# A change to a kernel

A Trainium2 kernel in raw Bass. Each change is traced through the code before it is run; then its result is given, and at the end why.

## The inputs

From the reference program:

~~~python
kernel_name = 'mk_adaln_attn_ffn_d1_seqx_r4_608ff7'
~~~

The reference program's inputs, by name, type and shape:

~~~text
x: float32 [64, 64, 512]
itok_B_0_7: int32 [64]
itok_B_0_6: int32 [64]
L0_cond_weights: float32 [8, 64, 64]
L0_attn_Wq: float32 [512, 2048]
L0_attn_Wk: float32 [512, 2048]
L0_attn_Wv: float32 [512, 2048]
L0_attn_Wb: float32 [512, 16]
L0_attn_bb: float32 [16]
L0_attn_Wg: float32 [512, 2048]
L0_attn_Wo: float32 [2048, 512]
L0_attn_qconv_w: float32 [2048, 4]
L0_attn_qconv_b: float32 [2048]
L0_attn_kconv_w: float32 [2048, 4]
L0_attn_kconv_b: float32 [2048]
L0_attn_qn_w: float32 [128]
L0_attn_qn_b: float32 [128]
L0_attn_kn_w: float32 [128]
L0_attn_kn_b: float32 [128]
L0_cond2_W: float32 [512, 512]
L0_cond2_A: float32 [8, 16, 512]
L0_cond2_Bm: float32 [8, 512, 16]
L0_cond2_scalings: float32 [8]
L0_ffn_weight: float32 [512, 512]
L0_ffn_bias: float32 [512]
~~~

## The kernel

This version passes the check below. Parts that the changes do not touch are left out, as marked.

~~~python
from contextlib import ExitStack
import concourse.bass as bass
from concourse import mybir
F32 = mybir.dt.float32
F32R = mybir.dt.float32r
BF16 = mybir.dt.bfloat16
I32 = mybir.dt.int32
ALU = mybir.AluOpType
ACT = mybir.ActivationFunctionType
AX = mybir.AxisListType
P = 128
LN_EPS = 1e-5
FFN_EPS = 1e-8
QB = 127.0
ROUND = 1.5 * 2.0**23
SLOT_TILES = {
    0: ([("z", 0, None, 0), ("o", -1, 2, 0)], [("o", -1, 2, 1), ("bt", 0, None, 0)]),
    1: ([("o", -1, 2, 2)], [("o", -1, 2, 3)]),
# ... lines 19 to 47 stand in the diff
    B, L, D = x.shape
    H = Wb.shape[1]
    DK = Wq.shape[1] // H
    KC = D // P
    TOK = B * L
    GROUP = 512
    GROUPS = TOK // GROUP
    HT = GROUP // P
    ROWS = GROUP // L
    SET = 4
    SETS = H // SET
    UNITS = GROUPS * H
    HALF = GROUP // 2
    HROWS = ROWS // 2
# ... lines 62 to 68 stand in the diff
    w_heads = {n: w.rearrange("(k p) (h c) -> h p k c", p=P, c=P) for n, w in (("q", Wq), ("k", Wk), ("g", Wg))}
    wv_parts = Wv.rearrange("(k p) (s c) -> s k p c", p=P, s=SETS)
    wo_rows = Wo.rearrange("(h p) d -> h p d", p=P)
    keep_rows = nc.dram_tensor("keep_rows", [H, TOK], F32).ap()
    parts = {n: nc.dram_tensor(f"parts_{n}", [H, P, 2, 512], F32).ap() for n in "qkgvo"}
    parts_w2 = nc.dram_tensor("parts_w2", [KC, P, 2, 512], F32).ap()
    gamma_row = nc.dram_tensor("gamma_row", [D], F32).ap()
    with ExitStack() as ctx:
        def sb(name, shape, dt=F32):
# ... lines 78 to 83 left out
        w_big = {n: sb(f"w{n}", [P, 2, KC, D], F32R) for n in "ov"}
# ... lines 85 to 87 left out
        acc = sb("acc", [P, 2, HT, D])
# ... lines 89 to 91 left out
        c_ = {n: sb(f"c_{n}", [P, C_RING, GROUP]) for n in "qk"}
        sq = {n: sb(f"sq_{n}", [P, 2, GROUP]) for n in "qk"}
        rstd = sb("rstd", [P, GROUP])
        r_parts = sb("r_parts", [P, GROUP], F32R)
        keep = sb("keep", [P, 2, HALF])
        decay = sb("decay", [P, HALF])
# ... lines 98 to 107 stand in the diff
        xam_hi, xam_lo = sb("xam_hi", [P, HALF], F32R), sb("xam_lo", [P, HALF], F32R)
        x2_hi, x2_lo = sb("x2_hi", [P, KC, HALF], F32R), sb("x2_lo", [P, KC, HALF], F32R)
        wb = sb("wb", [P, 2 * KC * H + P - H], F32R)
        ident = sb("ident", [P, P])
        ident_bf = sb("ident_bf", [P, P], BF16)
# ... lines 113 to 116 left out
        conv = sb("conv", [P, 2, H, 5])
        ln = {"q": sb("ln_q", [P, 3]), "k": sb("ln_k", [P, 3])}
        bb_col = sb("bb_col", [H, 1])
        ad_scale = sb("ad_scale", [P, B])
# ... lines 121 to 126 left out
        st = sb("st", [P, 12, HT])
        pj_a, pj_b = bank("pj_a"), bank("pj_b")
        cen = {"q": bank("cen_q"), "k": bank("cen_k")}
        var = bank("var")
        m0 = bank("m0")
# ... lines 132 to 146 stand in the diff
            tap0_q tap0_k tap_q tap_k silu_q silu_k shi_q shi_k slo_q slo_k gated
            sq_q sq_k cc_q cc_k seed newton_a newton_b rr r_hi r_split n_q n_k aff_q aff_k
            scanned og_odd oghi oglo ht_hi beta_done keep_done x2_hi xam_mul xam_hi xam_lo ssq absmax small
            row_seed qa qb quant biased scaled""".split()
# ... lines 151 to 160 stand in the diff
            if 0 <= U - 3 < UNITS:
                ring_order.append(("pv", U - 3, 0))
        ring_no = {t: n for n, t in enumerate(ring_order)}
        def ring_bank(kind, n, t):
            return ring[ring_no[kind, n, t] % 2]
        def made(kind, n, t=0):
            no = ring_no[kind, n, t]
            return S[f"ring_mm{no % 2}"], no // 2 + 1
        def taken(kind, n, t=0):
            no = ring_no[kind, n, t]
            return S[f"ring_free{no % 2}"], no // 2 + 1
        def made_sem(kind, n, t=0):
            return made(kind, n, t)[0]
        def taken_sem(kind, n, t=0):
            return taken(kind, n, t)[0]
        def split_blocks(U):
            if U < 0:
                return [("q", 0), ("k", 0), ("g", 0)]
            own = [(n, U + 1) for n in "qkg"] if U + 1 < H else []
            return own[:1] + SPLIT_PARTS.get(U, []) + own[1:]
        split_order = [b for U in range(-1, H + 3) for b in split_blocks(U)]
        split_no = {b: n for n, b in enumerate(split_order)}
# ... lines 183 to 186 left out
        def block_both(name, n):
            if name in "qkg":
                return w_both[name][:].rearrange("p t k c -> p t (k c)").bitcast(F32)
            return w_big[name][:, :, n % 4, :].bitcast(F32)
        def block_src(name, n):
            if name in "qkg":
# ... lines 193 to 199 stand in the diff
        def rows8(ap):
            return ap.rearrange("p (b t) -> p b t", t=L)
        def even_odd(ap, b):
            return ap.rearrange("p (i b t) -> p b i t", b=2, t=L)[:, b]
        ctx.enter_context(nc.allow_non_contiguous_dma(reason="small columns, loaded once"))
        block = ctx.enter_context(nc.Block())
        @block.sync
# ... lines 207 to 221 stand in the diff
                if g:
                    sp.wait_ge(*made("cond", g - 1, HT - 1))
                for b in range(ROWS):
                    subj = sp.value_load(subj_row[0:1, bass.ds(g * ROWS + b, 1)], min_val=0, max_val=cond_w.shape[0] - 1)
                    at = L * (b % 2)
# ... lines 227 to 249 left out
            def load_o(s, part):
                if part == 0:
                    if s % SETS:
                        sp.wait_ge(*made("o", s - 1, HT - 1))
                    else:
# ... lines 255 to 260 stand in the diff
                    if g == 0:
# ... lines 262 to 311 stand in the diff
                if first or U < H + 3:
# ... lines 313 to 322 stand in the diff
                if 0 <= U - 1 < UNITS:
# ... lines 324 to 331 stand in the diff
                    sp.dma_start(bias_b, ffn_b.rearrange("(o d) -> o d", o=1).broadcast_to([P, D])).then_inc(S["rows_in"], 16)
                if h == 8 and 1 <= g < GROUPS:
                    for part in range(SET):
# ... lines 335 to 351 stand in the diff
            G = nc.gpsimd
            pool.memset(ident[:], 0.0).then_inc(S["setup_pool"], 1)
            pool.memset(cond_pair[:], 0.0).then_inc(S["setup_pool"], 1)
            pool.memset(wb[:].bitcast(F32), 0.0).then_inc(S["setup_pool"], 1)
# ... lines 356 to 373 left out
                G.tensor_tensor(lo, raw_slot(name, no), hi.bitcast(F32), ALU.subtract).then_inc(S["w_split"], 1)
# ... lines 375 to 388 left out
            def add_bias(g, t):
                if g == 0 and t == 0:
                    pool.wait_ge(S["rows_in"], 32)
                pool.wait_ge(*made("x2", g, t))
                a = acc[:, g % 2, t, :]
                G.tensor_tensor(a, a, bias_b, ALU.add).then_inc(S["biased"], 1)
            for b in split_blocks(-1):
                split_lo(b)
            for U in range(SLOTS):
# ... lines 398 to 408 left out
                for b in blocks:
                    if b[0] in "kg":
# ... lines 411 to 418 stand in the diff
            V = nc.vector
            count = [0]
            def step(ins):
                count[0] += 1
                ins.then_inc(S["setup_dve"], 1)
                dve.wait_ge(S["setup_dve"], count[0])
# ... lines 425 to 436 left out
            for j in range(4):
                step(V.tensor_scalar(pick[:, j, :], ones, signs[:, j, :], 0.0, ALU.mult, ALU.add))
            dve.wait_ge(S["wb_in"], 16)
# ... lines 440 to 485 stand in the diff
                                ring_bank("cond", g, t)[:].rearrange("p (k c) -> p k c", k=KC),
                                ht_hi[:, :, t * P:(t + 1) * P].bitcast(F32), ALU.subtract).then_inc(taken_sem("cond", g, t), 1)
            def keep_row(g):
# ... lines 489 to 496 stand in the diff
                dve.wait_ge(*made("bt", g))
                V.tensor_copy(beta_tok[:].rearrange("p i h -> p (i h)"), ring_bank("bt", g, 0)[:, 0:HT * H]
                              ).then_inc(taken_sem("bt", g), 1)
# ... lines 500 to 516 left out
                V.tensor_tensor(x2_lo[:, :, cols], ring_bank("x2", g, t)[:].rearrange("p (k c) -> p k c", k=KC),
                                x2_hi[:, :, cols].bitcast(F32), ALU.subtract).then_inc(taken_sem("x2", g, t), 1)
# ... lines 519 to 522 left out
                V.tensor_tensor(rows8(xam[:]), rows8(ring_bank("xa", g, i)[:, 0:HALF]), sc.broadcast_to([P, HROWS, L]),
                                ALU.mult).then_inc(taken_sem("xa", g, i), 1)
# ... lines 525 to 555 left out
            def quantize(g, t):
                no = HT * g + t + 1
                a = hb[:, t % 2, :]
                V.tensor_scalar(a, a, st[:, 7, t:t + 1], QB, ALU.mult, ALU.min).then_inc(S["qa"], 1)
                dve.wait_ge(S["qa"], no)
                V.tensor_scalar(a, a, -QB, ROUND, ALU.max, ALU.add).then_inc(S["qb"], 1)
# ... lines 562 to 569 stand in the diff
                dve.wait_ge(*made("f", g, t))
                if g == 0 and t == 0:
                    dve.wait_ge(S["rows_in"], 32)
# ... lines 573 to 576 left out
                a = acc[:, g % 2, t, :]
                V.tensor_tensor(a, a, bank_[:], ALU.add).then_inc(taken_sem("f", g, t), 1)
            def take(U, at):
# ... lines 580 to 585 stand in the diff
                        beta_columns(n)
                    elif kind == "v":
# ... lines 588 to 653 left out
            for U in range(SLOTS):
# ... lines 655 to 675 left out
                if 0 <= U - 3 < UNITS:
                    gate_out(U - 3)
# ... lines 678 to 686 stand in the diff
                act.wait_ge(S[f"raw_in{no % RAW_SLOTS}"], 16 * (no // RAW_SLOTS + 1))
                if name in "qkg":
                    if n:
                        act.wait_ge(S[f"proj_{name}"], n)
                        act.wait_ge(S[f"saved_{name}"], 16 * n)
                else:
                    if n >= SET:
                        act.wait_ge(*made(name, n // SET - 1, HT - 1))
                        act.wait_ge(S[f"saved_{name}"], 16 * (n // SET * SET))
                    elif name == "o":
                        act.wait_ge(S["w2_out"], 64)
                A.activation(block_tile(name, n)[0], raw_slot(name, no), ACT.Identity).then_inc(S["w_hi_done"], 1)
# ... lines 699 to 703 left out
            def beta_rows(g):
                act.wait_ge(*made("z", g))
# ... lines 706 to 713 stand in the diff
                if t > 1:
                    act.wait_ge(*made("h", g, t - 2))
                elif g:
                    act.wait_ge(*made("h", g - 1, t + 2))
# ... lines 718 to 720 left out
            def dense_out(g, t):
                bank_ = ring_bank("h", g, t)
                act.wait_ge(*made("h", g, t))
                if t > 1:
                    act.wait_ge(S["quant"], HT * g + t - 1)
# ... lines 726 to 734 stand in the diff
            def row_seed(g, p):
                pair = slice(2 * p, 2 * p + 2)
                act.wait_ge(S["small"], SMALL * (PAIRS * g + p) + 1)
                A.activation(st[:, 3, pair], st[:, 2, pair], ACT.Abs_reciprocal_sqrt).then_inc(S["row_seed"], 1)
            def turned(g, t):
# ... lines 740 to 753 stand in the diff
                        x2_high(n, t)
                    elif kind == "h":
# ... lines 756 to 789 left out
            def gate(u):
# ... lines 791 to 793 left out
                A.activation(gt[:, u % GT_RING, :], pj["g"][:], ACT.Silu).then_inc(S["gated"], 1)
            def gated_hi(u):
                act.wait_ge(*taken("pv", u))
                act.wait_ge(S["og_odd"], u + 1)
# ... lines 798 to 807 stand in the diff
                    squares("q", U - 1)
# ... lines 809 to 842 left out
        def _(pe):
            T = nc.tensor
            def three(psum, pairs, start=True, stop=True):
                last = None
                for n, (lh, ll, rh, rl) in enumerate(pairs):
                    for m, (a, b) in enumerate(((lh, rh), (lh, rl), (ll, rh))):
# ... lines 849 to 878 stand in the diff
                    pe.wait_ge(S[f"ring_free{no % 2}"], no // 2)
# ... lines 880 to 888 left out
            def make_z(g):
                pe.wait_ge(*taken("cond", g, HT - 1))
                free_bank("z", g)
                three(ring_bank("z", g, 0)[:], [(wb[:, 2 * H * k:2 * H * k + P], wb[:, 2 * H * k + H:2 * H * k + H + P],
                                                 ht_hi[:, k, :], ht_lo[:, k, :]) for k in range(KC)]
                      ).then_inc(made_sem("z", g), 1)
            def make_beta_columns(g):
# ... lines 896 to 902 stand in the diff
                if t == 0:
                    if s < SETS:
                        pe.wait_ge(S["w_split"], split_no["v", s * SET + 3] + 1)
# ... lines 906 to 923 left out
            def turn_x2(g, t):
                pe.wait_ge(*taken("o", SETS * g + SETS - 1, t))
                free_bank("x2", g, t)
                for k in range(KC):
                    mm = T.transpose(ring_bank("x2", g, t)[:, k * P:(k + 1) * P], acc[:, g % 2, t, k * P:(k + 1) * P], ident[:])
                mm.then_inc(made_sem("x2", g, t), 1)
            def adapter_down(g, i):
                pe.wait_ge(*taken("x2", g, 2 * i + 1))
                free_bank("xa", g, i)
# ... lines 933 to 944 stand in the diff
            def turn_xq(g, t):
                pe.wait_ge(S["quant"], HT * g + t + 1)
                free_bank("xqt", g, t)
                for k in range(KC):
                    mm = T.transpose(ring_bank("xqt", g, t)[:].bitcast(BF16)[:, k * P:(k + 1) * P],
                                     xq[:, t % 2, k * P:(k + 1) * P], ident_bf[:])
                mm.then_inc(made_sem("xqt", g, t), 1)
            def ffn(g, t):
                pe.wait_ge(*taken("xqt", g, t))
                free_bank("f", g, t)
                for k in range(KC):
# ... lines 956 to 965 stand in the diff
                        make_beta_columns(n)
                    elif kind == "v":
# ... lines 968 to 1035 left out
            def attend(u):
# ... lines 1037 to 1040 left out
                for b in range(ROWS):
                    at, cols = L * (b % 2), slice(b // 2 * L, (b // 2 + 1) * L)
                    mm = T.matmul((ring_bank("pv", u, 0), m0)[b % 2][:, cols], v[at:at + L, s % 2, b // 2, j * P:(j + 1) * P],
                                  decay[at:at + L, cols], start=True, stop=True)
# ... lines 1045 to 1050 stand in the diff
                    project("k", U)
                if U % 2 == 0 and 2 <= U <= UNITS:
# ... lines 1053 to 1090 left out
~~~

## The check

Each version is built for the chip and then run in the instruction-level simulator with its race detector on. The run must end, and the outputs must be finite and agree with the reference within bounds. A version can fail by a data race, a semaphore race, a deadlock, NaN or inf, wrong values, a read of memory that it has not written, or a refusal by the build. The simulator fills memory that was never written with NaN and refuses most reads of bytes that still belong to an earlier tile. The race detector takes semaphore waits and drains, with what follows from them, as order. Queue order serves between TensorE's matmuls and transposes, except in the row-tile case below; on another engine it does not order a compute instruction's write after an earlier compute instruction's read, whatever the distance. It also counts as data races, when nothing orders them, two engines on one PSUM bank and 32-partition quadrant, reads included; two matmuls from different row tiles of one tiling mode into one bank and quadrant; and two Pool instructions in which different Q7 cores both read or both write the same 16 partitions, the cores being counted from each operand's start partition. A wait on an engine's compute instruction covers its earlier compute instructions. Most reads of SBUF or PSUM bytes last written under another tensor's name are refused, padding included.

## Change 1, to the kernel above

~~~diff
--- before.py
+++ after.py
@@ -19,29 +19,52 @@
     2: ([("v", 0, 0, 0)], [("v", 0, 0, 1)]),
     3: ([("v", 0, 0, 2), ("v", 0, 0, 3)], [("o", -1, 3, 0)]),
     4: ([("o", -1, 3, 1)], [("o", -1, 3, 2), ("o", -1, 3, 3)]),
-    5: ([("x2", -1, None, 0), ("v", 0, 1, 0), ("x2", -1, None, 1)], [("xa", -1, None, 0), ("v", 0, 1, 1)]),
-    6: ([("h", -1, None, 0)], [("x2", -1, None, 2), ("h", -1, None, 1), ("x2", -1, None, 3)]),
-    7: ([("v", 0, 1, 2), ("small", -1, None, 0), ("xa", -1, None, 1)],
-        [("v", 0, 1, 3), ("quant", -1, None, 0), ("quant", -1, None, 1), ("h", -1, None, 2)]),
-    8: ([("xqt", -1, None, 0), ("xqt", -1, None, 1), ("h", -1, None, 3)],
-        [("f", -1, None, 0), ("f", -1, None, 1), ("small", -1, None, 1)]),
-    9: ([("o", 0, 0, 0), ("o", 0, 0, 1), ("quant", -1, None, 2), ("quant", -1, None, 3)],
-        [("xqt", -1, None, 2), ("o", 0, 0, 2), ("xqt", -1, None, 3), ("o", 0, 0, 3)]),
-    10: ([("f", -1, None, 2), ("v", 0, 2, 0)], [("f", -1, None, 3), ("v", 0, 2, 1)]),
-    11: ([("v", 0, 2, 2)], [("v", 0, 2, 3)]),
+    5: ([("v", 0, 1, 0), ("x2", -1, None, 0)], [("v", 0, 1, 1), ("x2", -1, None, 1)]),
+    6: ([("v", 0, 1, 2), ("xa", -1, None, 0)], [("h", -1, None, 0), ("x2", -1, None, 2)]),
+    7: ([("h", -1, None, 1), ("x2", -1, None, 3), ("v", 0, 1, 3)],
+        [("small", -1, None, 0), ("xa", -1, None, 1), ("quant", -1, None, 0), ("quant", -1, None, 1)]),
+    8: ([("h", -1, None, 2), ("h", -1, None, 3), ("xqt", -1, None, 0)], [("xqt", -1, None, 1), ("small", -1, None, 1)]),
+    9: ([("o", 0, 0, 0), ("f", -1, None, 0), ("quant", -1, None, 2), ("quant", -1, None, 3), ("o", 0, 0, 1)],
+        [("o", 0, 0, 2), ("f", -1, None, 1), ("o", 0, 0, 3)]),
+    10: ([("v", 0, 2, 0), ("xqt", -1, None, 2)], [("v", 0, 2, 1), ("xqt", -1, None, 3)]),
+    11: ([("v", 0, 2, 2), ("f", -1, None, 2)], [("v", 0, 2, 3), ("f", -1, None, 3)]),
     12: ([("o", 0, 1, 0)], [("o", 0, 1, 1)]),
     13: ([("o", 0, 1, 2)], [("o", 0, 1, 3)]),
     14: ([("v", 0, 3, 0)], [("v", 0, 3, 1)]),
     15: ([("v", 0, 3, 2), ("v", 0, 3, 3)],
          [("cond", 1, None, 0), ("cond", 1, None, 1), ("cond", 1, None, 2), ("cond", 1, None, 3)]),
 }
-NO_BANK = ("small", "quant")
+FIRST_TILES = {
+    0: ([], [("ad", 0, None, 0)]),
+    1: ([("sa", 0, None, 0)], [("sb", 0, None, 0)]),
+    2: ([], [("sw", 0, None, 0)]),
+    3: ([], [("sw", 0, None, 1), ("gam", 0, None, 0)]),
+    4: ([("sw", 0, None, 2)], [("sw", 0, None, 3)]),
+    5: ([("st", 0, None, 0)], [("st", 0, None, 1)]),
+    6: ([("st", 0, None, 2)], [("st", 0, None, 3)]),
+}
+LAST_TILES = {
+    13: ([("o", 0, 1, 2)], [("o", 0, 1, 3), ("v", 0, 3, 0)]),
+    14: ([("v", 0, 3, 1)], [("v", 0, 3, 2), ("v", 0, 3, 3)]),
+    15: ([], [("o", 0, 2, 0), ("o", 0, 2, 1), ("o", 0, 2, 2)]),
+}
+END_TILES = {
+    0: ([("o", -1, 2, 3)], []),
+    3: ([("o", -1, 3, 0), ("o", -1, 3, 1), ("x2", -1, None, 0), ("o", -1, 3, 2), ("x2", -1, None, 1), ("o", -1, 3, 3)],
+        [("xa", -1, None, 0), ("h", -1, None, 0), ("x2", -1, None, 2), ("h", -1, None, 1), ("x2", -1, None, 3),
+         ("small", -1, None, 0), ("xa", -1, None, 1), ("quant", -1, None, 0), ("quant", -1, None, 1), ("h", -1, None, 2),
+         ("xqt", -1, None, 0), ("h", -1, None, 3), ("f", -1, None, 0), ("xqt", -1, None, 1), ("small", -1, None, 1),
+         ("f", -1, None, 1), ("quant", -1, None, 2), ("quant", -1, None, 3), ("xqt", -1, None, 2), ("f", -1, None, 2),
+         ("xqt", -1, None, 3), ("f", -1, None, 3)]),
+}
+NO_BANK = ("small", "quant", "ad", "gam")
 SPLIT_PARTS = {0: [("v", 0), ("v", 1)], 1: [("v", 2), ("v", 3)], 3: [("v", 4), ("v", 5)], 4: [("v", 6), ("v", 7)],
-               5: [("o", 0), ("o", 1)], 6: [("o", 2), ("o", 3)], 8: [("v", 8), ("v", 9)], 9: [("v", 10), ("v", 11)],
+               6: [("o", 0), ("o", 1)], 7: [("o", 2), ("o", 3)], 8: [("v", 8), ("v", 9)], 9: [("v", 10), ("v", 11)],
                10: [("o", 4), ("o", 5)], 11: [("o", 6), ("o", 7)], 12: [("v", 12), ("v", 13)], 13: [("v", 14), ("v", 15)],
                14: [("o", 8), ("o", 9)], 15: [("o", 10), ("o", 11)],
                18: [("o", 12), ("o", 13), ("o", 14), ("o", 15)]}
-RAW_SLOTS = 2
+RAW_SLOTS = 4
+SAVE_LAG = 3
 OG_RING, GT_RING, C_RING = 6, 4, 3
 def adaln_attn_ffn(nc, x, subjects, adapters, cond_w, Wq, Wk, Wv, Wb, bb, Wg, Wo, qconv_w, qconv_b,
                    kconv_w, kconv_b, qn_w, qn_b, kn_w, kn_b, W2, A2, B2, scalings, ffn_w, ffn_b, out):
@@ -62,7 +85,7 @@
     NAD, RANK = A2.shape[0], A2.shape[1]
     PAIRS = HT // 2
     SMALL = 10
-    SLOTS = UNITS + 11
+    SLOTS = UNITS + 4
     assert DK == P and D == 512 and NAD * RANK == P and H == 16 and L == 64 and HT == 4 and D == SET * P
     x_rows = x.rearrange("b l d -> (b l) d").rearrange("(g i p) d -> g i p d", p=P, i=HT)
     out_rows = out.rearrange("b l d -> (b l) d").rearrange("(g i p) d -> g i p d", p=P, i=HT)
@@ -98,10 +121,12 @@
         gt = sb("gt", [P, GT_RING, GROUP])
         rows_b = sb("rows_b", [P, 2, D])
         gamma_b, bias_b = rows_b[:, 0, :], rows_b[:, 1, :]
-        raw = rows_b
         tern = sb("tern", [P, KC, D], BF16)
         xq, xqt = sb("xq", [P, 2, D], BF16), sb("xqt", [P, 2, D], BF16)
         hb = sb("hb", [P, 2, D])
+        raw = [rows_b[:, 0, :], rows_b[:, 1, :], hb[:, 0, :], hb[:, 1, :]]
+        beta_row = xq[0:H].rearrange("p a d -> p (a d)").bitcast(F32)
+        keep_row_ = xqt[0:H].rearrange("p a d -> p (a d)").bitcast(F32)
         a_hi, a_lo = sb("a_hi", [P, KC, P], F32R), sb("a_lo", [P, KC, P], F32R)
         b_hi, b_lo = sb("b_hi", [P, D], F32R), sb("b_lo", [P, D], F32R)
         xam = sb("xam", [P, HALF])
@@ -132,15 +157,15 @@
         ring = [bank("ring0"), bank("ring1")]
         pj = {"q": pj_a, "k": pj_b, "g": pj_a}
         bc_banks = [{"q": var, "k": pj_b}, cen]
-        w2_src = v
-        a_src, b_src, ad_src = c_["q"][:, 0, :], c_["k"][:, 0, :], y["q"]
+        w2_src, ffn_src = acc[:, 1], v[:, 1]
+        a_src, b_src, ad_src = v[:, 0, 2, :], v[:, 0, 3, :], decay
         wb_raw = y["k"][:, 0:KC * H].rearrange("p (k c) -> p k c", k=KC)
-        junk = [gt[:, t, :] for t in range(KC)]
+        sums_out = tern[:, 0:2, :].rearrange("p k d -> p (k d)").bitcast(F32)
         ones = sq["q"][:, 0, 0:P]
-        SETUP_LOADS = 1 + KC + 4 + 4 + 1 + 2
-        SETUP_GAMMA, SETUP_TERN, SETUP_W2, SETUP_DVE = 26, 40, 48, 56
-        names = """setup_in dense_in subj_in wb_in gamma_out w2_out setup_pool setup_dve setup_act setup_pe
-            x_in cond_in raw_in0 raw_in1 keep_out keep_in0 keep_in1 rows_in out_done
+        TAB_LOADS, LATE_LOADS = 4 + 4 + 1, 1 + KC + 2
+        SETUP_DVE, LATE_GAMMA, LATE_TERN = 22, 8, 22
+        names = """tab_in late_in dense_in subj_in wb_in gamma_out w2_out setup_pool setup_dve setup_act late_dve
+            x_in cond_in raw_in0 raw_in1 raw_in2 raw_in3 keep_out keep_in0 keep_in1 rows_in out_done
             saved_q saved_k saved_g saved_v saved_o wq_in wk_in wg_in wv_in wo_in
             w_hi_done w_split ring_mm0 ring_mm1 ring_free0 ring_free1
             proj_q proj_k proj_g cen_q cen_k var scores bc_q bc_k weighed
@@ -151,10 +176,15 @@
         S = {n: sem(n) for n in names}
         def tiles_at(U, at):
             g, h = divmod(U, H)
-            if h not in SLOT_TILES:
-                return []
+            none = ([], [])
+            if g == GROUPS:
+                tiles = END_TILES.get(h, none)[at]
+            elif g == GROUPS - 1 and h in LAST_TILES:
+                tiles = LAST_TILES[h][at]
+            else:
+                tiles = SLOT_TILES[h][at] + (FIRST_TILES.get(h, none)[at] if g == 0 else [])
             return [(kind, (g + d) * SETS + s if s is not None else g + d, t)
-                    for kind, d, s, t in SLOT_TILES[h][at] if 0 <= g + d < GROUPS]
+                    for kind, d, s, t in tiles if 0 <= g + d < GROUPS]
         ring_order = [("cond", 0, t) for t in range(HT)]
         for U in range(SLOTS):
             ring_order += [t for at in range(2) for t in tiles_at(U, at) if t[0] not in NO_BANK]
@@ -193,7 +223,7 @@
                 return w_heads[name][n]
             return wv_parts[n // 4, n % 4] if name == "v" else wo_rows[n]
         def raw_slot(name, no):
-            t = raw[:, no % RAW_SLOTS, :]
+            t = raw[no % RAW_SLOTS]
             return t.rearrange("p (k c) -> p k c", k=KC) if name in "qkg" else t
         def wo_loads(kind, n):
             return 64 * (5 * n + 1 if kind == "h" else 5 * (n // SETS) - 3 + n % SETS)
@@ -207,15 +237,23 @@
         def _(sp):
             def save(name, n):
                 sp.dma_start(parts[name][n], block_both(name, n)).then_inc(S[f"saved_{name}"], 16)
+            saved = [0]
+            def save_splits(end):
+                while saved[0] < end:
+                    sp.wait_ge(S["w_split"], saved[0] + 1)
+                    save(*split_order[saved[0]])
+                    saved[0] += 1
             def load_raw(block_):
                 name, n = block_
                 no = split_no[block_]
                 if no >= RAW_SLOTS:
                     sp.wait_ge(S["w_split"], no - RAW_SLOTS + 1)
-                    save(*split_order[no - RAW_SLOTS])
                 sp.dma_start(raw_slot(name, no), block_src(name, n)).then_inc(S[f"raw_in{no % RAW_SLOTS}"], 16)
+                save_splits(no - SAVE_LAG + 1)
             def load_x(g):
-                if g > 1:
+                if g == 1:
+                    sp.wait_ge(*made("sw", 0, KC - 1))
+                elif g > 1:
                     sp.wait_ge(S["out_done"], 16 * HT * (g - 1))
                 sp.dma_start(acc[:, g % 2], x_rows[g].rearrange("i p d -> p i d")).then_inc(S["x_in"], 16)
             def load_cond(g):
@@ -255,6 +293,10 @@
                         sp.wait_ge(*made("h", s // SETS - 1, HT - 1))
                 n = (s % SETS) * SET + part
                 sp.dma_start(block_both("o", n), parts["o"][n]).then_inc(S["wo_in"], 16)
+            def load_last_w2(part):
+                if part == 0:
+                    sp.wait_ge(*made("v", GROUPS * SETS - 1, HT - 1))
+                sp.dma_start(block_both("v", part), parts_w2[part]).then_inc(S["wv_in"], 16)
             def load_w2(g, part):
                 if part == 0:
                     sp.wait_ge(*made("o", SETS * g + SETS - 1, HT - 1))
@@ -262,50 +304,49 @@
                         sp.wait_ge(S["saved_o"], 16 * H)
                         sp.wait_ge(S["w2_out"], 64)
                 sp.dma_start(block_both("o", part), parts_w2[part]).then_inc(S["wo_in"], 16)
-            for b in split_order[:RAW_SLOTS]:
-                load_raw(b)
             sp.dma_start(subj_row[:], subjects.rearrange("(o b) -> o b", o=1)).then_inc(S["subj_in"], 16)
             load_x(0)
-            sp.dma_start(w2_src[:, 1], ffn_w.rearrange("(t p) d -> p t d", p=P)).then_inc(S["dense_in"], 16)
-            sp.dma_start(w2_src[:, 0], W2.rearrange("(t p) d -> p t d", p=P)).then_inc(S["dense_in"], 16)
+            load_raw(split_order[0])
+            load_raw(split_order[1])
             sp.wait_ge(S["subj_in"], 16)
             sp.wait_ge(S["setup_pool"], 2)
             load_cond(0)
-            sp.dma_start(a_src, A2.rearrange("n r d -> (n r) d")).then_inc(S["setup_in"], 16)
-            for t in range(KC):
-                sp.dma_start(b_src[:, t * P:(t + 1) * P].rearrange("p (n r) -> p n r", n=NAD),
-                             B2[:, t * P:(t + 1) * P, :].rearrange("n o r -> o n r")).then_inc(S["setup_in"], 16)
+            for i, (cw, cb) in enumerate(((qconv_w, qconv_b), (kconv_w, kconv_b))):
+                sp.dma_start(conv[:, i, :, 0:4], cw.rearrange("(h p) t -> p h t", p=P)).then_inc(S["tab_in"], 16)
+                sp.dma_start(conv[:, i, :, 4:5], cb.rearrange("(h p o) -> p h o", p=P, o=1)).then_inc(S["tab_in"], 16)
             sp.dma_start(wb_raw, Wb.rearrange("(k p) h -> p k h", p=P)).then_inc(S["wb_in"], 16)
-            for i, (cw, cb) in enumerate(((qconv_w, qconv_b), (kconv_w, kconv_b))):
-                sp.dma_start(conv[:, i, :, 0:4], cw.rearrange("(h p) t -> p h t", p=P)).then_inc(S["setup_in"], 16)
-                sp.dma_start(conv[:, i, :, 4:5], cb.rearrange("(h p o) -> p h o", p=P, o=1)).then_inc(S["setup_in"], 16)
+            load_raw(split_order[2])
             for n, w, b in (("q", qn_w, qn_b), ("k", kn_w, kn_b)):
-                sp.dma_start(ln[n][:, 0:1], w.rearrange("(p o) -> p o", o=1)).then_inc(S["setup_in"], 16)
-                sp.dma_start(ln[n][:, 1:2], b.rearrange("(p o) -> p o", o=1)).then_inc(S["setup_in"], 16)
-            sp.dma_start(bb_col[:], bb.rearrange("(p o) -> p o", o=1)).then_inc(S["setup_in"], 16)
-            sp.dma_start(ad_src[:, 0:B].bitcast(I32), adapters.rearrange("(o b) -> o b", o=1).broadcast_to([P, B])
-                         ).then_inc(S["setup_in"], 16)
-            sp.dma_start(ad_src[:, 64:65], scalings.rearrange("(n o u) -> n o u", o=1, u=1).broadcast_to([NAD, RANK, 1])
-                         ).then_inc(S["setup_in"], 16)
-            load_raw(split_order[2])
-            sp.wait_ge(S["setup_act"], KC)
-            sp.wait_ge(S["setup_dve"], SETUP_GAMMA)
-            sp.dma_start(gamma_row.rearrange("(t p) -> p t", p=P), st[:, 1, :]).then_inc(S["gamma_out"], 16)
-            sp.wait_ge(S["setup_dve"], SETUP_W2)
-            for k in range(KC):
-                sp.dma_start(parts_w2[k], block_both("o", k)).then_inc(S["w2_out"], 16)
+                sp.dma_start(ln[n][:, 0:1], w.rearrange("(p o) -> p o", o=1)).then_inc(S["tab_in"], 16)
+                sp.dma_start(ln[n][:, 1:2], b.rearrange("(p o) -> p o", o=1)).then_inc(S["tab_in"], 16)
+            sp.dma_start(bb_col[:], bb.rearrange("(p o) -> p o", o=1)).then_inc(S["tab_in"], 16)
+            def save_out(g, t):
+                sp.wait_ge(*taken("f", g, t))
+                sp.dma_start(out_rows[g, t], acc[:, g % 2, t, :]).then_inc(S["out_done"], 16)
+            def load_late():
+                sp.dma_start(ad_src[:, 0:B].bitcast(I32), adapters.rearrange("(o b) -> o b", o=1).broadcast_to([P, B])
+                             ).then_inc(S["late_in"], 16)
+                sp.dma_start(ad_src[:, 64:65], scalings.rearrange("(n o u) -> n o u", o=1, u=1).broadcast_to([NAD, RANK, 1])
+                             ).then_inc(S["late_in"], 16)
+                sp.dma_start(a_src, A2.rearrange("n r d -> (n r) d")).then_inc(S["late_in"], 16)
+                for t in range(KC):
+                    sp.dma_start(b_src[:, t * P:(t + 1) * P].rearrange("p (n r) -> p n r", n=NAD),
+                                 B2[:, t * P:(t + 1) * P, :].rearrange("n o r -> o n r")).then_inc(S["late_in"], 16)
             for U in range(SLOTS):
                 g, h = divmod(U, H)
                 first = U < H
                 if g < GROUPS and h in (0, 4, 8, 12) and g * SETS + h // 4 >= SETS:
                     for part in range(SET):
                         load_v(g * SETS + h // 4, part)
-                if h == 2 and g >= 1 and g * SETS - 1 >= SETS:
+                if h == (1 if g == GROUPS else 2) and g > 1:
                     for part in range(SET):
                         load_o(g * SETS - 1, part)
-                if h == 5 and g >= 1:
+                if h == 5 and 1 <= g < GROUPS:
                     for part in range(SET):
                         load_w2(g - 1, part)
+                if U == UNITS - 1:
+                    for part in range(SET):
+                        load_last_w2(part)
                 if h in (10, 14) and 1 <= g < GROUPS:
                     for part in range(SET):
                         load_o(g * SETS + (h - 6) // 4, part)
@@ -313,10 +354,21 @@
                     blocks = split_blocks(U)
                     for b in blocks:
                         load_raw(b)
-                    if U == H + 2:
-                        for b in split_order[-RAW_SLOTS:]:
-                            sp.wait_ge(S["w_split"], split_no[b] + 1)
-                            save(*b)
+                    if U == 0:
+                        load_late()
+                    elif U == 1:
+                        sp.dma_start(w2_src, W2.rearrange("(t p) d -> p t d", p=P)).then_inc(S["dense_in"], 16)
+                    elif U == 2:
+                        sp.wait_ge(S["dense_in"], 16)
+                        sp.dma_start(ffn_src, ffn_w.rearrange("(t p) d -> p t d", p=P)).then_inc(S["dense_in"], 16)
+                    elif U == 5:
+                        sp.wait_ge(*taken("sw", 0, KC - 1))
+                        for k in range(KC):
+                            sp.dma_start(parts_w2[k], block_both("o", k)).then_inc(S["w2_out"], 16)
+                        sp.wait_ge(S["late_dve"], LATE_GAMMA)
+                        sp.dma_start(gamma_row.rearrange("(t p) -> p t", p=P), st[:, 1, :]).then_inc(S["gamma_out"], 16)
+                    if U in (H - 1, H + 2):
+                        save_splits(split_no[blocks[-1]] + 1)
                 if H <= U + 1 < UNITS:
                     load_head("q", U + 1)
                     load_head("k", U + 1)
@@ -324,8 +376,8 @@
                     load_keep(U - 1)
                 if h == 0 and g < GROUPS:
                     sp.wait_ge(S["keep_done"], 2 * g + 2)
-                    sp.dma_start(keep_rows[:, g * GROUP:(g + 1) * GROUP], hb[0:H, 0, :]).then_inc(S["keep_out"], 16)
-                if h == 4 and g == 1:
+                    sp.dma_start(keep_rows[:, g * GROUP:(g + 1) * GROUP], keep_row_).then_inc(S["keep_out"], 16)
+                if U == H + 4:
                     sp.wait_ge(S["w_split"], len(split_order))
                     sp.wait_ge(S["gamma_out"], 16)
                     sp.dma_start(gamma_b, gamma_row.rearrange("(o d) -> o d", o=1).broadcast_to([P, D])).then_inc(S["rows_in"], 16)
@@ -335,17 +387,14 @@
                         load_o(g * SETS, part)
                 if H <= U + 1 < UNITS:
                     load_head("g", U + 1)
-                if h == 9 and g >= 1:
-                    for t in range(2):
-                        sp.wait_ge(*taken("f", g - 1, t))
-                        sp.dma_start(out_rows[g - 1, t], acc[:, (g - 1) % 2, t, :]).then_inc(S["out_done"], 16)
-                if h == 10 and g >= 1:
-                    for t in range(2, 4):
-                        sp.wait_ge(*taken("f", g - 1, t))
-                        sp.dma_start(out_rows[g - 1, t], acc[:, (g - 1) % 2, t, :]).then_inc(S["out_done"], 16)
+                if h in (10, 12) and 1 <= g < GROUPS:
+                    for t in range(h - 10, h - 8):
+                        save_out(g - 1, t)
                 if h == 12 and g + 1 < GROUPS:
                     load_x(g + 1)
                     load_cond(g + 1)
+            for t in range(HT):
+                save_out(GROUPS - 1, t)
             sp.wait_ge(S["out_done"], 16 * HT * GROUPS)
         @block.gpsimd
         def _(pool):
@@ -411,8 +460,11 @@
                         split_lo(b)
                 if 0 <= U - 2 < UNITS:
                     affine(U - 2)
-                if h in (5, 6) and g >= 1:
-                    for t in (2 * (h - 5), 2 * (h - 5) + 1):
+                if g == GROUPS and h == 3:
+                    for t in range(HT):
+                        add_bias(g - 1, t)
+                elif h in (6, 8) and 1 <= g < GROUPS:
+                    for t in (h - 6, h - 5):
                         add_bias(g - 1, t)
         @block.vector
         def _(dve):
@@ -440,46 +492,53 @@
             wb_pairs = wb[:, 0:2 * KC * H].rearrange("p (k t c) -> p k t c", k=KC, t=2)
             step(V.tensor_copy(wb_pairs[:, :, 0, :], wb_raw))
             step(V.tensor_tensor(wb_pairs[:, :, 1, :], wb_raw, wb_pairs[:, :, 0, :].bitcast(F32), ALU.subtract))
-            dve.wait_ge(S["setup_in"], 16 * SETUP_LOADS)
+            dve.wait_ge(S["tab_in"], 16 * TAB_LOADS)
             for n in "qk":
                 step(V.tensor_scalar(ln[n][:, 2:3], ln[n][:, 0:1], -0.5, None, ALU.mult))
-            hot = st[:, 2:4, :].rearrange("p a b -> p (a b)")
-            step(V.tensor_reduce(st[:, 4, 0:1], hot, AX.X, ALU.add))
-            step(V.tensor_copy(ad_scale[:], ad_src[:, 0:B].bitcast(I32)))
-            step(V.tensor_scalar(ad_scale[:], ad_scale[:], st[:, 4, 0:1], ad_src[:, 64:65], ALU.is_equal, ALU.mult))
-            dve.wait_ge(S["setup_act"], 4)
-            step(V.tensor_scalar(st[:, 1, :], st[:, 0, :], 1.0 / D, None, ALU.mult))
-            assert count[0] == SETUP_GAMMA
-            step(V.tensor_scalar(st[:, 5, :], st[:, 1, :], FFN_EPS, None, ALU.add))
-            step(V.reciprocal(st[:, 6, :], st[:, 5, :]))
-            for t in range(KC):
-                f = w2_src[:, 1, t, :]
-                step(V.tensor_scalar(f, f, st[:, 6, t:t + 1], ROUND, ALU.mult, ALU.add))
-            for t in range(KC):
-                f = w2_src[:, 1, t, :]
-                step(V.tensor_scalar(f, f, ROUND, 1.0, ALU.subtract, ALU.min))
-            for t in range(KC):
-                step(V.tensor_scalar((xqt, xq)[t // 2][:, t % 2, :], w2_src[:, 1, t, :], -1.0, None, ALU.max))
-            assert count[0] == SETUP_TERN
-            for k in range(KC):
-                dve.wait_ge(S["setup_pe"], k + 1)
-                bank_ = (pj_a, pj_b, cen["q"], cen["k"])[k]
-                step(V.tensor_copy(w_big["o"][:, 0, k, :], bank_[:]))
-                step(V.tensor_tensor(w_big["o"][:, 1, k, :], bank_[:], w_big["o"][:, 0, k, :].bitcast(F32), ALU.subtract))
-            assert count[0] == SETUP_W2
-            dve.wait_ge(S["setup_pe"], 5)
-            a_rows = [a[:].rearrange("p k c -> p (k c)") for a in (a_hi, a_lo)]
-            step(V.tensor_copy(a_rows[0], var[:]))
-            step(V.tensor_tensor(a_rows[1], var[:], a_rows[0].bitcast(F32), ALU.subtract))
-            dve.wait_ge(S["setup_pe"], 6)
-            step(V.tensor_copy(b_hi[:], m0[:]))
-            step(V.tensor_tensor(b_lo[:], m0[:], b_hi[:].bitcast(F32), ALU.subtract))
-            for t in range(KC):
-                dve.wait_ge(S["setup_pe"], 7 + t)
-                step(V.tensor_copy(tern[:, :, t * P:(t + 1) * P],
-                                   (ring[0], ring[1], pj_a, pj_b)[t][:].bitcast(BF16)[:, 0:D]
-                                   .rearrange("p (k c) -> p k c", k=KC)))
             assert count[0] == SETUP_DVE, count[0]
+            late = [0]
+            def late_step(ins):
+                late[0] += 1
+                ins.then_inc(S["late_dve"], 1)
+                dve.wait_ge(S["late_dve"], late[0])
+            def adapter_scales():
+                dve.wait_ge(S["late_in"], 16 * LATE_LOADS)
+                hot = st[:, 2:4, :].rearrange("p a b -> p (a b)")
+                late_step(V.tensor_reduce(st[:, 4, 0:1], hot, AX.X, ALU.add))
+                late_step(V.tensor_copy(ad_scale[:], ad_src[:, 0:B].bitcast(I32)))
+                late_step(V.tensor_scalar(ad_scale[:], ad_scale[:], st[:, 4, 0:1], ad_src[:, 64:65], ALU.is_equal, ALU.mult))
+            def split_setup(kind, t):
+                dve.wait_ge(*made(kind, 0, t))
+                bank_ = ring_bank(kind, 0, t)
+                if kind == "sw":
+                    hi, lo = w_big["o"][:, 0, t, :], w_big["o"][:, 1, t, :]
+                elif kind == "sa":
+                    hi, lo = (w[:].rearrange("p k c -> p (k c)") for w in (a_hi, a_lo))
+                else:
+                    hi, lo = b_hi[:], b_lo[:]
+                late_step(V.tensor_copy(hi, bank_[:]))
+                V.tensor_tensor(lo, bank_[:], hi.bitcast(F32), ALU.subtract).then_inc(taken_sem(kind, 0, t), 1)
+            def ternary():
+                dve.wait_ge(S["setup_act"], 4)
+                late_step(V.tensor_scalar(st[:, 1, :], st[:, 0, :], 1.0 / D, None, ALU.mult))
+                assert late[0] == LATE_GAMMA
+                late_step(V.tensor_scalar(st[:, 5, :], st[:, 1, :], FFN_EPS, None, ALU.add))
+                late_step(V.reciprocal(st[:, 6, :], st[:, 5, :]))
+                for t in range(KC):
+                    f = ffn_src[:, t, :]
+                    late_step(V.tensor_scalar(f, f, st[:, 6, t:t + 1], ROUND, ALU.mult, ALU.add))
+                for t in range(KC):
+                    f = ffn_src[:, t, :]
+                    late_step(V.tensor_scalar(f, f, ROUND, 1.0, ALU.subtract, ALU.min))
+                dve.wait_ge(*made("bt", 0))
+                dve.wait_ge(S["keep_out"], 16)
+                for t in range(KC):
+                    late_step(V.tensor_scalar((xqt, xq)[t // 2][:, t % 2, :], ffn_src[:, t, :], -1.0, None, ALU.max))
+                assert late[0] == LATE_TERN
+            def keep_ternary(t):
+                dve.wait_ge(*made("st", 0, t))
+                V.tensor_copy(tern[:, :, t * P:(t + 1) * P], ring_bank("st", 0, t)[:].bitcast(BF16)[:, 0:D]
+                              .rearrange("p (k c) -> p k c", k=KC)).then_inc(taken_sem("st", 0, t), 1)
             def cond_lo(g, t):
                 dve.wait_ge(S["ht_hi"], g * HT + t + 1)
                 V.tensor_tensor(ht_lo[:, :, t * P:(t + 1) * P],
@@ -489,8 +548,10 @@
                 dve.wait_ge(*taken("z", g))
                 if g:
                     dve.wait_ge(S["keep_out"], 16 * g)
-                row = hb[0:H, 0, :]
-                V.tensor_scalar(row, hb[0:H, 1, :], -1.0, 1.0, ALU.mult, ALU.add).then_inc(S["keep_done"], 1)
+                if g > 1:
+                    dve.wait_ge(*made("f", g - 2, HT - 1))
+                row = keep_row_
+                V.tensor_scalar(row, beta_row, -1.0, 1.0, ALU.mult, ALU.add).then_inc(S["keep_done"], 1)
                 dve.wait_ge(S["keep_done"], 2 * g + 1)
                 V.memset(rows8(row)[:, :, 0:1], 0.0).then_inc(S["keep_done"], 1)
             def beta_columns(g):
@@ -562,8 +623,8 @@
                 dve.wait_ge(S["qb"], no)
                 if t > 1:
                     dve.wait_ge(*made("xqt", g, t - 2))
-                elif g:
-                    dve.wait_ge(*made("xqt", g - 1, t + 2))
+                elif g + 1 < GROUPS:
+                    dve.wait_ge(*made("bt", g + 1))
                 V.tensor_scalar(xq[:, t % 2, :], a, ROUND, None, ALU.subtract).then_inc(S["quant"], 1)
             def scale_out(g, t):
                 bank_ = ring_bank("f", g, t)
@@ -580,6 +641,14 @@
                 for kind, n, t in tiles_at(U, at):
                     if kind == "cond":
                         cond_lo(n, t)
+                    elif kind == "ad":
+                        adapter_scales()
+                    elif kind in ("sa", "sb", "sw"):
+                        split_setup(kind, t)
+                    elif kind == "gam":
+                        ternary()
+                    elif kind == "st":
+                        keep_ternary(t)
                     elif kind == "z":
                         keep_row(n)
                     elif kind == "bt":
@@ -678,9 +747,12 @@
         @block.scalar
         def _(act):
             A = nc.scalar
-            act.wait_ge(S["dense_in"], 32)
-            for t in range(KC):
-                A.activation(junk[t], w2_src[:, 1, t, :], ACT.Abs, accum_out=st[:, 0, t:t + 1]).then_inc(S["setup_act"], 1)
+            def absolute_sums():
+                act.wait_ge(S["dense_in"], 32)
+                for t in range(KC):
+                    if t:
+                        act.wait_ge(S["setup_act"], t)
+                    A.activation(sums_out, ffn_src[:, t, :], ACT.Abs, accum_out=st[:, 0, t:t + 1]).then_inc(S["setup_act"], 1)
             def split_hi(block_):
                 name, n = block_
                 no = split_no[block_]
@@ -706,8 +778,8 @@
                 if g:
                     act.wait_ge(*made("bt", g - 1))
                 if g > 1:
-                    act.wait_ge(S["quant"], HT * (g - 1))
-                A.activation(hb[0:H, 1, :], ring_bank("z", g, 0)[0:H, :], ACT.Sigmoid, bias=bb_col[:]
+                    act.wait_ge(*made("xqt", g - 2, HT - 1))
+                A.activation(beta_row, ring_bank("z", g, 0)[0:H, :], ACT.Sigmoid, bias=bb_col[:]
                              ).then_inc(taken_sem("z", g), 1)
             def x2_high(g, t):
                 act.wait_ge(*made("x2", g, t))
@@ -726,9 +798,6 @@
                 else:
                     act.wait_ge(S["quant"], HT * g)
                     act.wait_ge(S["small"], SMALL * PAIRS * g)
-                    if g + 1 < GROUPS:
-                        act.wait_ge(S["keep_out"], 16 * (g + 2))
-                        act.wait_ge(*made("bt", g + 1))
                 A.activation(hb[:, t % 2, :], bank_[:], ACT.Square, accum_out=st[:, 0, t:t + 1]).then_inc(S["ssq"], 1)
                 act.wait_ge(S["ssq"], HT * g + t + 1)
                 A.activation(hb[:, t % 2, :], bank_[:], ACT.Identity).then_inc(taken_sem("h", g, t), 1)
@@ -740,14 +809,16 @@
                 act.wait_ge(*made("xqt", g, t))
                 if t > 1:
                     act.wait_ge(*made("f", g, t - 2))
-                elif g:
-                    act.wait_ge(*made("f", g - 1, t + 2))
+                elif g + 1 < GROUPS:
+                    act.wait_ge(S["keep_out"], 16 * (g + 2))
                 A.activation(xqt[:, t % 2, :], ring_bank("xqt", g, t)[:].bitcast(BF16)[:, 0:D], ACT.Identity
                              ).then_inc(taken_sem("xqt", g, t), 1)
             def take(U, at):
                 for kind, n, t in tiles_at(U, at):
                     if kind == "cond":
                         cond_hi(n, t)
+                    elif kind == "gam":
+                        absolute_sums()
                     elif kind == "z":
                         beta_rows(n)
                     elif kind == "x2":
@@ -798,10 +869,12 @@
                 if u >= OG_RING:
                     act.wait_ge(*made("o", (u - OG_RING) // SET, HT - 1))
                 A.activation(og_hi[:, u % OG_RING, :], gt[:, u % GT_RING, :], ACT.Identity).then_inc(S["oghi"], 1)
-            for b in split_blocks(-1):
-                split_hi(b)
+            split_hi(("q", 0))
             for t in range(HT):
                 cond_hi(0, t)
+            split_hi(("k", 0))
+            split_hi(("g", 0))
+            act.wait_ge(S["tab_in"], 16 * TAB_LOADS)
             for U in range(SLOTS):
                 blocks = split_blocks(U) if U < H + 3 else []
                 if 0 <= U - 1 < UNITS:
@@ -849,30 +922,7 @@
                         last = T.matmul(psum, a, b, start=start and n == 0 and m == 0,
                                         stop=stop and n == len(pairs) - 1 and m == 2)
                 return last
-            pe.wait_ge(S["dense_in"], 32)
-            pe.wait_ge(S["setup_in"], 16 * SETUP_LOADS)
-            pe.wait_ge(S["setup_dve"], 3)
-            for k in range(KC):
-                for t in range(KC):
-                    mm = T.transpose((pj_a, pj_b, cen["q"], cen["k"])[k][:, t * P:(t + 1) * P],
-                                     w2_src[:, 0, t, k * P:(k + 1) * P], ident[:])
-                mm.then_inc(S["setup_pe"], 1)
-            for k in range(KC):
-                mm = T.transpose(var[:, k * P:(k + 1) * P], a_src[:, k * P:(k + 1) * P], ident[:])
-            mm.then_inc(S["setup_pe"], 1)
-            for k in range(KC):
-                mm = T.transpose(m0[:, k * P:(k + 1) * P], b_src[:, k * P:(k + 1) * P], ident[:])
-            mm.then_inc(S["setup_pe"], 1)
-            pe.wait_ge(S["setup_dve"], SETUP_TERN)
-            for t in range(KC):
-                if t == 2:
-                    pe.wait_ge(S["setup_dve"], SETUP_TERN + 4)
-                src = (xqt, xq)[t // 2][:, t % 2, :]
-                for k in range(KC):
-                    mm = T.transpose((ring[0], ring[1], pj_a, pj_b)[t][:].bitcast(BF16)[:, k * P:(k + 1) * P],
-                                     src[:, k * P:(k + 1) * P], ident_bf[:])
-                mm.then_inc(S["setup_pe"], 1)
-            pe.wait_ge(S["setup_dve"], SETUP_DVE)
+            pe.wait_ge(S["setup_pool"], 2)
             def free_bank(kind, n, t=0):
                 no = ring_no[kind, n, t]
                 if no > 1:
@@ -896,7 +946,7 @@
                 pe.wait_ge(*taken("z", g))
                 free_bank("bt", g)
                 for i in range(HT):
-                    mm = T.transpose(ring_bank("bt", g, 0)[:, i * H:(i + 1) * H], hb[0:H, 1, i * P:(i + 1) * P],
+                    mm = T.transpose(ring_bank("bt", g, 0)[:, i * H:(i + 1) * H], beta_row[:, i * P:(i + 1) * P],
                                      ident[0:H, 0:H])
                 mm.then_inc(made_sem("bt", g), 1)
             def make_v(s, t):
@@ -933,12 +983,16 @@
                 three(ring_bank("xa", g, i)[:, 0:HALF], [(a_hi[:, k, :], a_lo[:, k, :], x2_hi[:, k, :], x2_lo[:, k, :])
                                                          for k in range(KC)]).then_inc(made_sem("xa", g, i), 1)
             def dense(g, t):
+                w2 = w_big["v" if g == GROUPS - 1 else "o"]
                 if t == 0:
-                    pe.wait_ge(S["wo_in"], wo_loads("h", g))
+                    if g == GROUPS - 1:
+                        pe.wait_ge(S["wv_in"], 64 * (GROUPS - 1) * SETS + 64)
+                    else:
+                        pe.wait_ge(S["wo_in"], wo_loads("h", g))
                 pe.wait_ge(S["xam_lo"], 2 * g + t // 2 + 1)
                 free_bank("h", g, t)
                 cols = slice(t % 2 * P, t % 2 * P + P)
-                three(ring_bank("h", g, t)[:], [(x2_hi[:, k, cols], x2_lo[:, k, cols], w_big["o"][:, 0, k, :], w_big["o"][:, 1, k, :])
+                three(ring_bank("h", g, t)[:], [(x2_hi[:, k, cols], x2_lo[:, k, cols], w2[:, 0, k, :], w2[:, 1, k, :])
                                                 for k in range(KC)], stop=False)
                 three(ring_bank("h", g, t)[:], [(xam_hi[:, cols], xam_lo[:, cols], b_hi[:], b_lo[:])],
                       start=False).then_inc(made_sem("h", g, t), 1)
@@ -956,10 +1010,30 @@
                     mm = T.matmul(ring_bank("f", g, t)[:], xqt[:, t % 2, k * P:(k + 1) * P], tern[:, k, :],
                                   start=(k == 0), stop=(k == KC - 1))
                 mm.then_inc(made_sem("f", g, t), 1)
+            def turn_setup(kind, t):
+                if kind == "sw":
+                    pe.wait_ge(S["dense_in"], 16)
+                elif kind == "st":
+                    pe.wait_ge(S["late_dve"], LATE_TERN)
+                else:
+                    pe.wait_ge(S["late_in"], 16 * LATE_LOADS)
+                free_bank(kind, 0, t)
+                bank_ = ring_bank(kind, 0, t)
+                for k in range(KC):
+                    cols = slice(k * P, (k + 1) * P)
+                    if kind == "st":
+                        mm = T.transpose(bank_[:].bitcast(BF16)[:, cols], (xqt, xq)[t // 2][:, t % 2, cols], ident_bf[:])
+                    elif kind == "sw":
+                        mm = T.transpose(bank_[:, cols], w2_src[:, k, t * P:(t + 1) * P], ident[:])
+                    else:
+                        mm = T.transpose(bank_[:, cols], (a_src if kind == "sa" else b_src)[:, cols], ident[:])
+                mm.then_inc(made_sem(kind, 0, t), 1)
             def make(U, at):
                 for kind, n, t in tiles_at(U, at):
                     if kind == "cond":
                         make_cond(n, t)
+                    elif kind in ("sa", "sb", "sw", "st"):
+                        turn_setup(kind, t)
                     elif kind == "z":
                         make_z(n)
                     elif kind == "bt":
@@ -1045,6 +1119,7 @@
                 mm.then_inc(made_sem("pv", u), 1)
             for t in range(HT):
                 make_cond(0, t)
+            pe.wait_ge(S["setup_dve"], SETUP_DVE)
             for U in range(SLOTS):
                 if U < UNITS:
                     project("q", U)
~~~

### Trace

1. Hunks in order.
- SLOT_TILES 5 to 11 are reordered. FIRST_, LAST_ and END_TILES are new, SPLIT_PARTS moves o0..o3 to U=6 and 7, and RAW_SLOTS is 4 with SAVE_LAG 3.
- SLOTS becomes UNITS+4.
- `raw` becomes two halves of `rows_b` plus two of `hb`. `beta_row` lies in `xq`, `keep_row_` in `xqt`.
- Sources move: W2 to `acc[:, 1]`, ffn to `v[:, 1]`, A and B to `v[:, 0, 2:4]`, adapters to `decay`, sums to `tern`. Setup semaphores are renamed.
- `tiles_at`, SP: lagged saves, late loads, W2 in `w_big["v"]` for the last group, `save_out`.
- Pool: bias slots.
- DVE: setup becomes ring tiles; new waits for `keep_row` and `quantize`.
- ACT: `absolute_sums`, new waits, prelude order.
- PE: the setup block becomes `turn_setup`; `dense` chooses its weights.

2. Do the constants agree? Old SETUP_GAMMA was 26. Three adapter steps and the `st[:, 1, :]` step leave the front part, giving 22 = SETUP_DVE.
Late steps: ad 3, sa 1 (4), sb 1 (5), sw0 (6), sw1 (7), gamma (8) = LATE_GAMMA; then 2 + 4 + 4 + 4 gives 22 = LATE_TERN.
TAB_LOADS is 9: four conv, four ln, one bb. LATE_LOADS is 7: two, A, four B. All counts match.

3. Can the raw ring stall? `load_raw(no)` waits `w_split >= no - 3`, loads, then saves blocks up to no-3. ACT's split of head n waits `saved_q >= 16 * n`.
Without v/o parts the same name recurs every 3 blocks, so block m needs m-3 saved, which SP issues right after loading m. At no=3 it waits `w_split` 1 and saves q0. With v parts the spacing is five.
o12 at U=18 needs saved_o 192; `save_splits` at U=15 covers o11. Heads are reloaded at U=15 after it. The completion counts are per slot: `raw_in0..3`, 16*(no//4+1). No cycle.

4. Is `hb` free of raw data before `dense_out(0, 0)` at U=22? `made("h",0,0)` follows PE's wo_in wait. That load follows `sp.wait_ge(S["saved_o"], 16 * H)`, and those saves follow w_split of o15, the last block. Both raw readers are therefore done. `rows_b` is reloaded after `w_split >= len(split_order)`.

5. Late sources. A and B sit in `v[:, 0, 2:4]`, read by PE at U=1; v tile 2 of set 0 is made at U=3 on the same PE queue, so its consumer follows both reads.
ffn in `v[:, 1]` is read by ACT and DVE at U=3; set 1 tile 0 is stored at U=5 in DVE's `take`, after ternary's own waits and `setup_act >= 4`.
W2 in `acc[:, 1]` is overwritten by `load_x(1)`, which waits `made("sw", 0, KC - 1)`.
The second dense load is issued only after `dense_in` 16, so PE's wait at 16 has one meaning.
`turn_setup` for sw places `w2_src[:, k, t*P..]` at column k of bank t, the old mapping with the names swapped.
`sums_out` is 2×512 bf16 seen as 512 fp32, its writes separated by `setup_act >= t`. The `tern` store follows those.

6. The `w_big["o"]` handover: sw tiles 0..3 are stored at U=2..4; SP at U=5 waits `taken("sw", 0, 3)` and writes parts_w2. ACT's split of o0 at U=6 waits `w2_out >= 64`. SP's two waits in the `U == 5` branch, `taken("sw", 0, KC - 1)` and `LATE_GAMMA`, need only events of U=4 or earlier beyond its raw loads, so no loop arises in this handover.

7. `xq` and `xqt` with two lives. Group 0: `ternary` waits `made("bt", 0)` and `keep_out` 16 before overwriting both; the DVE read in `keep_row` was waited through keep_done.
Group 1: `beta_rows(1)` waits made z, behind st on PE. `keep_row(1)` follows `made("st")`, which DVE waited.
Middle group g: `beta_rows` waits `made("xqt", g-2, 3)`; `keep_row` waits `made("f", g-2, 3)`; `quantize(g)` t=0,1 waits `made("bt", g+1)`; `turned` waits `keep_out` 16*(g+2), issued in slot 0 of that group.
Last group: these two waits vanish, yet the earlier PE reads precede `made("xqt", g, t)` and `made("h")` in PE order. The keep DMA of slot 0 precedes by a whole group; the line by which `load_keep` waits on it is left out.

8. Steady slot order. xa0 (slot 6) follows x2 1 (slot 5); h0 precedes x2 2; h1 precedes x2 3; xa1 follows it. quant 0 and 1 in slot 7 precede h2 and h3 in slot 8, whose `dense_out` waits quant t-1. xqt 0 precedes quant 2 and f0 precedes xqt 2.
Bias at slot 6 takes t 0 and 1, at slot 8 t 2 and 3, after x2 3 in slot 7. `save_out` at slots 10 and 12 follows f in 9 and 11. v set 1 tile 3 moves from the second to the first half of slot 7, so it is earlier for its reader.

9. Load counters. Per group wo_in gets set 4g-1, W2, 4g, 4g+1, 4g+2; W2 of group 1 is sixth, and `wo_loads("h",1)` is 64*6. The final o set is loaded at h=1 of g=GROUPS after `made("o", s-1, 3)`, which lies in END slot 0.
wv_in reaches 64*(GROUPS-1)*SETS before the last W2, plus 64 after; `dense` waits exactly that. `load_last_w2` waits for the last v set's tile 3, made in slot 14 of LAST_TILES.

10. END slot 3 by hand: o0, o1, x2 0, o2, x2 1, o3, xa0, h0, x2 2, h1, x2 3, small0, xa1, quant 0 and 1, h2, xqt0, h3, f0, xqt1, small1, f1, quant 2 and 3, xqt2, f2, xqt3, f3. Every `taken` or `made` named is earlier in the list. hb[0] for h2 follows quant 0. `add_bias` needs only made x2 and the Pool has nothing after it. The last pv is at U=UNITS+2, inside SLOTS.

11. Could o set 3 in the first half of UNITS+3 stand before its gated input? Unit 15's pv is in UNITS+2; the steady tile sat one slot later too, in the second half. DVE's `gate_out(U - 3)` is in the pv slot. The call sites of `gated_hi` and of the low part are left out, so whether they precede the first half's tiles is not shown. The same question for o set 2 at slot 15's second half has the old one-slot distance.

12. PE prelude: `setup_pool >= 2` gives ident and cond_pair; SETUP_DVE is waited before the loop. DVE's setup needs no PE, so cond tiles 2 and 3 get their banks from `cond_lo`. ACT waits `tab_in` before conv or bb_col use. Ring transposes clear and overwrite their bank, as the PSUM page of the Trainium skill states, and every bank is freed through `free_bank`.

13. Weighing: no fault is shown by the printed lines. The riskiest new access is the shared `xq`/`xqt` rows, closed by the waits on `made("bt", 0)`, `keep_out` and `made("xqt", g-2, 3)`. The remaining doubt is a tail deadlock around the last o set. The forecast is a pass.

Verdict before the run: it passes the check (chance of passing: 72 in 100).

### Result

The version passed the check. It also gave the right result on a Trainium2 chip.

## Why change 1 passed

A near version deadlocked:

~~~text
DeadlockException: Deadlock detected!
simulate(): machine quiescent with 10 timeline(s) still parked — deadlock:
  Core 0: SP waits for an instruction of its own.
  Core 0: SP is stuck at I-658 (DMACopy, kernel.py:266): saved_g (Sem124) is 240 and must be >= 256. SP I-689 (DMACopy, kernel.py:239) would add 16, but comes 19 instructions after this wait, on the same engine.
  Core 0: ACT is stuck at I-12138 (EventSemaphore, just before kernel.py:863): proj_g (Sem140) is 16 and must be >= 17. PE I-17780 (Matmult, kernel.py:920) would add 1, but comes 12 instructions after I-17768, where PE is stuck; 111 more instructions would add to it.
[cut]
~~~

From that version to this one:

~~~diff
--- before.py
+++ after.py
@@ -238,4 +238,10 @@
             def save(name, n):
                 sp.dma_start(parts[name][n], block_both(name, n)).then_inc(S[f"saved_{name}"], 16)
+            saved = [0]
+            def save_splits(end):
+                while saved[0] < end:
+                    sp.wait_ge(S["w_split"], saved[0] + 1)
+                    save(*split_order[saved[0]])
+                    saved[0] += 1
             def load_raw(block_):
                 name, n = block_
@@ -244,7 +250,5 @@
                     sp.wait_ge(S["w_split"], no - RAW_SLOTS + 1)
                 sp.dma_start(raw_slot(name, no), block_src(name, n)).then_inc(S[f"raw_in{no % RAW_SLOTS}"], 16)
-                if no >= SAVE_LAG:
-                    sp.wait_ge(S["w_split"], no - SAVE_LAG + 1)
-                    save(*split_order[no - SAVE_LAG])
+                save_splits(no - SAVE_LAG + 1)
             def load_x(g):
                 if g == 1:
@@ -364,8 +368,6 @@
                         sp.wait_ge(S["late_dve"], LATE_GAMMA)
                         sp.dma_start(gamma_row.rearrange("(t p) -> p t", p=P), st[:, 1, :]).then_inc(S["gamma_out"], 16)
-                    if U == H + 2:
-                        for b in split_order[-SAVE_LAG:]:
-                            sp.wait_ge(S["w_split"], split_no[b] + 1)
-                            save(*b)
+                    if U in (H - 1, H + 2):
+                        save_splits(split_no[blocks[-1]] + 1)
                 if H <= U + 1 < UNITS:
                     load_head("q", U + 1)
~~~

The easiest place to break is the lagged save at the end of the heads. Blocks run q15, o8, o9, k15, g15 at `U = 14` and o10, o11 at `U = 15`. With `SAVE_LAG = 3`, loading o11 saves only as far as k15, so g15, o10 and o11 stay unsaved. The next `load_raw` is o12, at `U = 18`. Yet `load_head("g", U + 1)` runs on SP at `U = 15` and needs the 16th saved g head.

The line that keeps it right is `if U in (H - 1, H + 2):` with `save_splits(split_no[blocks[-1]] + 1)`, placed before the head loads. The counter `saved[0]` prevents a second save of the same block.

The near version drained only at `U == H + 2`. Its message fits: `saved_g` is 240 = 15 × 16 and must be 256, and SP I-689, a later save, would supply it 19 instructions after the blocked I-658. I-658 is likely the g load for unit 16, which is head 0 of group 1; the body of `load_head` is left out. ACT's wait for `proj_g` 17 likely follows from that. The rule comes from the message and the code: SP issues in order, so a wait cannot be met by a later instruction of its own.

The trace in hindsight. The forecast was right. Step 3 decided it: "`save_splits` at U=15 covers o11. Heads are reloaded at U=15 after it." It checked o12's 192 but did not count g15's 256, and step 13 ranked `xq`/`xqt` as riskier.

Step 11 is false in "has the old one-slot distance": unit 11's pv is in slot 14 and steady o set 2 began in slot 16, two slots later; one slot is new for set 2, though steady set 3 already had it.

Step 12's "`setup_pool >= 2` gives ident" overstates: the first two of the three printed increments follow memsets to 0.0, and the diagonal's writer is left out. Its appeal to the PSUM page is too wide as well: the page says that a transpose clears the bank's status bits and overwrites, whatever its flag, only for 1- or 2-byte elements, and the `sa`, `sb` and `sw` transposes are fp32.

Steps 7 (`load_keep`), 11 (`gated_hi`) and 12 rested on left-out lines. The pass settles the tail deadlock doubt for this build; the right result on a chip agrees.

To carry over. When saves lag loads on one queue, list the blocks still unsaved after each gap in the loads, and check that a drain comes before any later wait on that same queue that needs their count.
